# Output projection by Strassen quarters extended to all inner blocks, with a placement guard on the shared activation tiles

A Trainium2 kernel in Tile, reviewed for correctness before it was run.

## The reference

~~~python
import numpy as np
import jax
import jax.numpy as jnp
def _softmax(x, axis=-1):
    return jax.nn.softmax(x, axis=axis)
def _gelu(x):
    return jax.nn.gelu(x, approximate=True)
def _silu(x):
    return jax.nn.silu(x)
def _sigmoid(x):
    return jax.nn.sigmoid(x)
def _layernorm(x, axis=-1, eps=1e-05):
    m = jnp.mean(x, axis=axis, keepdims=True)
    v = jnp.var(x, axis=axis, keepdims=True)
    return (x - m) / jnp.sqrt(v + eps)
def _scatter_add(tgt, idx, src, axis=0):
    return tgt.at[idx].add(src)
def _segment_sum(src, seg, n):
    return jax.ops.segment_sum(src, seg, n)
kernel_name = 'mk_cond_seq_d1_seqx_r2_4bd396'
def setup_inputs(seed: int=0):
    np.random.seed(seed)
    _w = jnp.asarray
    def _rec_inputs():
        import jax
        import jax.numpy as jnp
        _rk = jax.random.key(seed)
        x = -0.0002928 + 1 * jax.random.normal(jax.random.fold_in(_rk, 1), (8, 1024, 512), jnp.float32)
        _lenS = 1024 - jax.random.randint(jax.random.fold_in(_rk, 7), (8,), 0, max(1, 1024 // 4) + 1, jnp.int32)
        _lenS2 = 1024 - jax.random.randint(jax.random.fold_in(_rk, 8), (8,), 0, max(1, 1024 // 4) + 1, jnp.int32)
        cond_1024 = 0.0061147 + 1.02565 * jax.random.normal(jax.random.fold_in(_rk, 11), (8, 512), jnp.float32)
        return (x, cond_1024)
    x, cond_1024 = _rec_inputs()
    def _L0_cond_setup():
        import jax, jax.numpy as jnp
        import numpy as np
        D = 512
        H = 16
        HD = 4 * D
        B, T = (4, 512)
        EPS = 1e-05
        def _layernorm(x, g, b):
            mu = jnp.mean(x, axis=-1, keepdims=True)
            var = jnp.mean(jnp.square(x - mu), axis=-1, keepdims=True)
            return (x - mu) * jax.lax.rsqrt(var + EPS) * g + b
        def _attention(x, Wqkv, Wproj, bproj):
            b, t, c = x.shape
            hd = c // H
            qkv = (x @ Wqkv).reshape(b, t, 3, H, hd).transpose(2, 0, 3, 1, 4)
            q, k, v = (qkv[0], qkv[1], qkv[2])
            scale = hd ** (-0.5)
            scores = jnp.einsum('bhqd,bhkd->bhqk', q, k) * scale
            causal = jnp.tril(jnp.ones((t, t), bool))
            scores = jnp.where(causal, scores, -jnp.inf)
            attn = jax.nn.softmax(scores, axis=-1)
            out = jnp.einsum('bhqk,bhkd->bhqd', attn, v)
            out = out.transpose(0, 2, 1, 3).reshape(b, t, c)
            return out @ Wproj + bproj
        key = jax.random.key(seed)
        ks = jax.random.split(key, 12)
        s = 0.02
        return {'x': jax.random.normal(ks[0], (B, T, D), jnp.float32), 'condition': jax.random.normal(ks[1], (B, D), jnp.float32), 'Wqkv': jax.random.normal(ks[2], (D, 3 * D), jnp.float32) * s, 'Wproj': jax.random.normal(ks[3], (D, D), jnp.float32) * s, 'bproj': jnp.zeros((D,), jnp.float32), 'W1': jax.random.normal(ks[4], (D, HD), jnp.float32) * s, 'b1': jnp.zeros((HD,), jnp.float32), 'W2': jax.random.normal(ks[5], (HD, D), jnp.float32) * s, 'b2': jnp.zeros((D,), jnp.float32), 'g1': jnp.ones((D,), jnp.float32), 'be1': jnp.zeros((D,), jnp.float32), 'g2': jnp.ones((D,), jnp.float32), 'be2': jnp.zeros((D,), jnp.float32), 'Wada': jax.random.normal(ks[6], (D, 6 * D), jnp.float32) * s, 'bada': jax.random.normal(ks[7], (6 * D,), jnp.float32) * s}
    _L0_cond_all = _L0_cond_setup()
    _L0_cond_in = {k: v for k, v in _L0_cond_all.items() if k in ('Wqkv', 'Wproj', 'bproj', 'W1', 'b1', 'W2', 'b2', 'g1', 'be1', 'g2', 'be2', 'Wada', 'bada')}
    del _L0_cond_all
    return {'x': x, 'cond_1024': cond_1024, 'L0_cond_Wqkv': _L0_cond_in['Wqkv'], 'L0_cond_Wproj': _L0_cond_in['Wproj'], 'L0_cond_bproj': _L0_cond_in['bproj'], 'L0_cond_W1': _L0_cond_in['W1'], 'L0_cond_b1': _L0_cond_in['b1'], 'L0_cond_W2': _L0_cond_in['W2'], 'L0_cond_b2': _L0_cond_in['b2'], 'L0_cond_g1': _L0_cond_in['g1'], 'L0_cond_be1': _L0_cond_in['be1'], 'L0_cond_g2': _L0_cond_in['g2'], 'L0_cond_be2': _L0_cond_in['be2'], 'L0_cond_Wada': _L0_cond_in['Wada'], 'L0_cond_bada': _L0_cond_in['bada']}
def reference(x, cond_1024, L0_cond_Wqkv, L0_cond_Wproj, L0_cond_bproj, L0_cond_W1, L0_cond_b1, L0_cond_W2, L0_cond_b2, L0_cond_g1, L0_cond_be1, L0_cond_g2, L0_cond_be2, L0_cond_Wada, L0_cond_bada):
    import jax
    import jax.numpy as jnp
    def _L0_cond_ref(x, condition, Wqkv, Wproj, bproj, W1, b1, W2, b2, g1, be1, g2, be2, Wada, bada):
        import jax, jax.numpy as jnp
        import numpy as np
        D = 512
        H = 16
        HD = 4 * D
        B, T = (4, 512)
        EPS = 1e-05
        def _layernorm(x, g, b):
            mu = jnp.mean(x, axis=-1, keepdims=True)
            var = jnp.mean(jnp.square(x - mu), axis=-1, keepdims=True)
            return (x - mu) * jax.lax.rsqrt(var + EPS) * g + b
        def _attention(x, Wqkv, Wproj, bproj):
            b, t, c = x.shape
            hd = c // H
            qkv = (x @ Wqkv).reshape(b, t, 3, H, hd).transpose(2, 0, 3, 1, 4)
            q, k, v = (qkv[0], qkv[1], qkv[2])
            scale = hd ** (-0.5)
            scores = jnp.einsum('bhqd,bhkd->bhqk', q, k) * scale
            causal = jnp.tril(jnp.ones((t, t), bool))
            scores = jnp.where(causal, scores, -jnp.inf)
            attn = jax.nn.softmax(scores, axis=-1)
            out = jnp.einsum('bhqk,bhkd->bhqd', attn, v)
            out = out.transpose(0, 2, 1, 3).reshape(b, t, c)
            return out @ Wproj + bproj
        mod = jax.nn.silu(condition) @ Wada + bada
        sh_a, sc_a, gt_a, sh_m, sc_m, gt_m = jnp.split(mod, 6, axis=1)
        xn = _layernorm(x, g1, be1)
        xm = xn * (1.0 + sc_a[:, None, :]) + sh_a[:, None, :]
        x = x + gt_a[:, None, :] * _attention(xm, Wqkv, Wproj, bproj)
        xn = _layernorm(x, g2, be2)
        xm = xn * (1.0 + sc_m[:, None, :]) + sh_m[:, None, :]
        h = jax.nn.gelu(xm @ W1 + b1, approximate=False)
        x = x + gt_m[:, None, :] * (h @ W2 + b2)
        return x
    x = _L0_cond_ref(x, cond_1024, L0_cond_Wqkv, L0_cond_Wproj, L0_cond_bproj, L0_cond_W1, L0_cond_b1, L0_cond_W2, L0_cond_b2, L0_cond_g1, L0_cond_be1, L0_cond_g2, L0_cond_be2, L0_cond_Wada, L0_cond_bada)
    return x
_drawn_inputs = setup_inputs
def setup_inputs(seed=0):
    import zlib
    import numpy as np
    out = dict(_drawn_inputs(seed))
    spreads = {'L0_cond_bproj': (0.0, 0.281),
     'L0_cond_b1': (0.0, 0.533),
     'L0_cond_b2': (0.0, 0.32),
     'L0_cond_g1': (1.0, 0.6),
     'L0_cond_be1': (0.0, 0.8),
     'L0_cond_g2': (1.0, 0.6),
     'L0_cond_be2': (0.0, 0.8)}
    factors = {'L0_cond_Wqkv': 3.113, 'L0_cond_Wproj': 3.082, 'L0_cond_bada': 8.0}
    for name, (base, spread) in spreads.items():
        noise = np.random.default_rng([zlib.crc32(name.encode()), seed]).standard_normal(out[name].shape)
        drawn = base * np.exp(spread * noise) if base else spread * noise
        out[name] = jnp.asarray(drawn.astype(out[name].dtype))
    for name, factor in factors.items():
        out[name] = (out[name] * factor).astype(out[name].dtype)
    return out
~~~

## The kernel before

This version passed the check below.

Parts that the change does not touch are left out, as marked.

~~~python
from contextlib import ExitStack
import concourse.bass as bass
import concourse.tile as tile
from concourse import mybir
from concourse.bass import ts
from concourse.masks import make_causal_mask, make_identity
from concourse._compat import with_exitstack
F32 = mybir.dt.float32
BF16 = mybir.dt.bfloat16
AF = mybir.ActivationFunctionType
ALU = mybir.AluOpType
AX = mybir.AxisListType
PSUM = bass.MemoryType.PSUM
H = 16
EPS = 1e-5
MASKED = -1e30
@with_exitstack
def kernel_body(
    ctx: ExitStack,
    tc: tile.TileContext,
    x: bass.AP,
    cond: bass.AP,
# ... lines 23 to 36 left out
):
    nc = tc.nc
    B, T, D = x.shape
    HD = W1.shape[1]
    P = 128
    hd = D // H
    scale = float(hd) ** -0.5
    TB = 512
    NTT = TB // P
    NHALF = T // TB
    NC = D // P
    NF = HD // P
    HPG = P // hd
    NMOD = 6 * NC
    NQ = HD // D
    HB = D // 2
    RING = 8
    const = ctx.enter_context(tc.tile_pool(name="const", bufs=1))
    wp = ctx.enter_context(tc.tile_pool(name="wp", bufs=RING))
    kvp = ctx.enter_context(tc.tile_pool(name="kvp", bufs=3))
    act = ctx.enter_context(tc.tile_pool(name="act", bufs=2))
    xrp = ctx.enter_context(tc.tile_pool(name="xrp", bufs=2))
    pp = ctx.enter_context(tc.tile_pool(name="pp", bufs=1))
    rowp = ctx.enter_context(tc.tile_pool(name="rowp", bufs=1))
    tmp = ctx.enter_context(tc.tile_pool(name="tmp", bufs=2))
    small = ctx.enter_context(tc.tile_pool(name="small", bufs=2))
    kept = ctx.enter_context(tc.tile_pool(name="kept", bufs=1, space=bass.MemoryType.DRAM))
    ps_st = ctx.enter_context(tc.tile_pool(name="ps_st", bufs=1, space=PSUM))
    ps_po = ctx.enter_context(tc.tile_pool(name="ps_po", bufs=1, space=PSUM))
    ps_l = ctx.enter_context(tc.tile_pool(name="ps_l", bufs=1, space=PSUM))
    ctx.enter_context(tc.manual_schedule())
    blocks = [(b, h) for b in range(B) for h in range(NHALF)]
    NB = len(blocks)
    now = {"PE": 0.0, "DVE": 0.0, "ACT": 0.0, "POOL": 0.0, "SP": 0.0, "DMA": 0.0}
# ... lines 71 to 73 left out
    NEVER = float("inf")
    SYNC, PIPE, SWITCH, TABLE = 100, 250, 150, 1283
    COLUMN = 0.84
    ISSUE, BEGIN, LAND = 425, 1000, 1200
# ... lines 78 to 136 left out
    banks = [ps_l.tile([P, TB], F32, tag=f"l{i}", name=f"bank_{i}") for i in range(3)]
    live = [False] * len(banks)
    BANK = "a bank"
# ... lines 140 to 179 left out
    MM = 853
    TR = 108
    def rows_of(w, i, k):
        r0 = (i * NC + k) * P
        return w[r0 : r0 + P, :]
    def quarter(w, i, kh, fh):
        r0, f0 = kh * HB, i * D + fh * HB
        if w is W2:
            r0, f0 = kh * (HD // 2) + i * HB, fh * HB
        return w[r0 : r0 + HB, f0 : f0 + HB].rearrange("(k p) n -> p k n", p=P)
    def mlp_steps(n):
        return [("u", n, i) for i in range(NQ)] + [("d", n, part) for part in range(4)]
    plan = {
        -1: [("mod", 0), ("mod", 1), ("sums", "k", 0), ("norm_columns_a",), ("at", 0)]
        + [("load_xa", 1), ("sums", "q", 0), ("k", 0), ("norm_a", 1), ("q", 0)]
        + [("sums", "v", 0), ("at", 1), ("v", 0)],
        0: [("load_xa", 2), ("preps",), ("k", 1), ("norm_a", 2), ("gates", "a"), ("q", 1)]
        + [("mod", 3), ("at", 2), ("v", 1), ("load_xr", 0), ("mod", 4), ("columns_m",), ("gates", "m")],
    }
    late = []
    for w in range(1, NB):
        n = w - 1
        m = mlp_steps(n)
        even = blocks[n][1] == 0
        rows_a = [("rows", blocks[n][0], "a")] if even else []
        rows_m = [("rows", blocks[n][0], "m")] if even else []
        own = m[:1] + ([("load_xa", w + 2)] if w + 2 < NB else []) + m[1:3]
        own += [("norm_a", w + 2)] if w + 2 < NB else []
        if w == NB - 1:
            steps = late[:2] + rows_a + [("proj", n), ("mt", n)] + late[2:]
            steps += rows_m + own + m[3:5] + [("load_xr", w)]
            late = m[5:]
        else:
            steps = late + [("v", w)] + rows_a + [("proj", n), ("mt", n), ("k", w + 1)]
            if w > 3 and blocks[w][1]:
                steps = late[:-1] + rows_a + [("proj", n), ("mt", n)] + late[-1:] + [("k", w + 1)]
            if w == 2:
                steps = late + [("v", w), ("k", w + 1)] + rows_a + [("proj", n), ("mt", n)]
            if w == 1:
                steps = rows_a + [("k", w + 1), ("proj", n), ("mt", n)]
            early_v = [("v", w + 1)] if w > 2 and not blocks[w][1] else []
            steps += early_v + [("q", w + 1)] + rows_m + own
            at = [("at", w + 2)] if w + 2 < NB else []
            if blocks[w][1] == 0:
                steps += m[3:5] + [("load_xr", w)]
                late = m[5:6] + at + m[6:]
            else:
                steps += m[3:5] + [("load_xr", w)] + m[5:6] + at
                late = m[6:]
        plan[w] = steps
    n = NB - 1
    plan[NB] = late[:-1] + [("beside", late[-1]), ("proj", n), ("mt", n)] + mlp_steps(n)
    kept_sums = {}
    column_source = {"k": (Wqkv, 1), "q": (Wqkv, 0), "v": (Wqkv, 2)}
    def by_quarters(n):
        return 0 < n < NB - 1 and (blocks[n][1])
    def source_of(step):
        kind = step[0]
        if kind == "u":
            return W1, step[-1]
        if kind == "proj":
            return Wproj, 0
        return column_source[kind]
    ORDER = ("A11", "A12", "S2", "S1", "S3", "S4", "A22")
    DOWN_ORDER = (("A11", "S1"), ("S4", "A12"), ("S2",), ("S3", "A22"))
    AT = {"A11": (0, 0), "A12": (1, 0), "A22": (1, 1)}
    FULL = {"A11": (0, 0), "A12": (1, 0), "A21": (0, 1), "A22": (1, 1)}
    RAW = ((0, 0), (1, 0), (0, 1), (1, 1))
    GATES = {"a": (2, bproj), "m": (5, b2)}
    def raw_step(step):
        return step[0] in ("k", "q", "v") and step[1] == 0
    def pieces_of(step):
        kind = step[0]
        if kind == "mod":
            return [(Wada, step[1], kh, fh) for kh, fh in RAW]
        if kind == "gates":
            return [(Wada, GATES[step[1]][0], kh, fh) for kh, fh in RAW]
        if kind == "beside":
            return pieces_of(step[1])
        if kind == "proj" and not by_quarters(step[1]):
            return [(Wproj, 0, k) for k in range(NC)]
        if kind == "d":
            return [
                (W2, i, *AT[a]) if a in AT else (W2, i, a)
                for a in DOWN_ORDER[step[2]]
                for i in range(NQ)
            ]
        if kind == "sums":
            return [(*source_of(step[1:]), kh, fh) for kh, fh in RAW]
        if raw_step(step):
            return []
        if kind in ("k", "q", "v", "u", "proj"):
            w, i = source_of(step)
            return [(w, i, *AT[a]) if a in AT else (w, i, a) for a in ORDER]
        return []
    order = [at for w in range(-1, NB + 1) for step in plan[w] for at in pieces_of(step)]
    costs = {"at": 16 * TR, "mt": 16 * TR, "gates": 4 * MM, "mod": 32 * TR}
    costs.update({kind: 14 * MM for kind in ("k", "q", "v", "u", "proj")})
    def planned_time(w):
        parts = sum(8 * MM * len(DOWN_ORDER[step[2]]) for step in plan[w] if step[0] == "d")
        return parts + sum(costs.get(step[0], 0) for step in plan[w])
    ring, used, taken = [], set(), [0]
    freed = {}
    def fetch():
        while len(ring) < len(order) and (len(ring) < RING or len(ring) - RING in used):
            i = len(ring)
            at = order[i]
            is_sum = isinstance(at[2], str)
            if is_sum and (id(at[0]), *at[1:]) not in kept_sums:
                return
            w = wp.tile([P, D], F32, tag="w", name=f"w_{i}")
# ... lines 291 to 313 left out
    cond_sb = tmp.tile([P, TB], F32, tag="y", name="cond_sb")[:B, :]
# ... lines 315 to 317 left out
    rows = tmp.tile([P, TB], F32, tag="y", name="rows")[:n_rows, :P]
# ... lines 319 to 323 left out
    O_G1, O_BE1, O_G2, O_BE2, O_BPROJ, O_B2, O_B1, O_BADA = at
    by_pe = {"a0", "a1", "m0", "m1", f"m{NB - 2}", f"m{NB - 1}"}
    Q = P // NTT
    def hat_tile(key):
        return tmp.tile([P, NTT, D], F32, tag="hat", name=f"hat_{key}", bufs=1)
    def load_x(n):
        b, h = blocks[n]
        rows = hat_tile(f"a{n}")
        written["hat free"] = NEVER
# ... lines 333 to 342 left out
    ident = const.tile([P, P], F32, tag="ident", name="ident")
    make_identity(nc, ident)
    mask = const.tile([P, P], F32, tag="mask", name="mask")
    make_causal_mask(nc, mask, MASKED)
    eps = const.tile([P, 1], F32, tag="eps", name="eps")
    nc.gpsimd.memset(eps, EPS)
    ones = const.tile([P, hd], F32, tag="ones", name="ones")
    nc.gpsimd.memset(ones, 1.0)
    minus_half = const.tile([P, NTT], F32, tag="minus_half", name="minus_half")
    nc.gpsimd.memset(minus_half, -0.5)
    minus_ones = const.tile([P, P], BF16, tag="minus_ones", name="minus_ones")
    nc.gpsimd.memset(minus_ones, -1.0)
    mcols = const.tile([P, NTT, P], BF16, tag="mcols", name="mcols")
    nc.gpsimd.memset(mcols, 0.0)
    ident_b = const.tile([P, P], BF16, tag="ident_b", name="ident_b")
    nc.vector.tensor_copy(ident_b, ident)
    cond_act = tmp.tile([P, TB], F32, tag="top", name="cond_act", bufs=1)[:B, :]
    nc.scalar.activation(cond_act, cond_sb, AF.Silu)
    warm = const.tile([P, 1], F32, tag="warm", name="warm")
# ... lines 362 to 366 left out
    condT = const.tile([P, NC, B], F32, tag="condT", name="condT")
# ... lines 368 to 370 left out
    cols = const.tile([P, n_rows], F32, tag="cols", name="cols")
    nc.vector.tensor_copy(cols, pcols)
    modT = const.tile([P, NMOD, B], F32, tag="modT", name="modT")
# ... lines 374 to 399 left out
    def norm_columns(name, shift_at, gain_at, o_g, o_b):
        gain = const.tile([P, NC, B], F32, tag=f"gain{name}", name=f"gain{name}")
        shift = const.tile([P, NC, B], F32, tag=f"shift{name}", name=f"shift{name}")
        one_plus = small.tile([P, NC, B], F32, tag="onep", name=f"onep{name}")
# ... lines 404 to 411 left out
    def gates(kind):
# ... lines 413 to 418 left out
        b_gate = tmp.tile([P, D], F32, tag="y", name=f"b_gate_{kind}")[:B, :]
        b_out = tmp.tile([P, D], F32, tag="y", name=f"b_out_{kind}")[:B, :]
# ... lines 421 to 440 left out
        for name, row in ((f"g{kind}", b_gate), (f"gb{kind}", b_out)):
            kept_rows[name] = kept.tile([B, D], F32, tag=f"kept_{name}", name=f"kept_{name}")
            nc.sync.dma_start(kept_rows[name], row)
            note_dma(200, [("gate", kind)])
    def gate_broadcasts(b, kind):
        name = f"g{kind}"
        row = rowp.tile([P, D], F32, tag=f"row{name}", name=f"row_{name}_{b}")
# ... lines 448 to 450 left out
    def bias_row(n, kind):
        b = blocks[n][0]
        row = rowp.tile([P, D], F32, tag="rowgb", name=f"row_gb{kind}_{n}")
        nc.sync.dma_start(row, kept_rows[f"gb{kind}"][b : b + 1, :].to_broadcast([P, D]))
# ... lines 455 to 496 left out
    def normalize(tiles, key, sources):
# ... lines 498 to 500 left out
        mv = small.tile([P, NTT, 2], F32, tag="mv", name=f"mv_{key}")
        rstd = small.tile([P, NTT], F32, tag="rstd", name=f"rstd_{key}")
        offset = small.tile([P, NTT], F32, tag="offset", name=f"offset_{key}")
        def statistics(t):
            st = small.tile([P, nc.vector.BN_STATS_DIM], F32, tag="st", name=f"st_{key}_{t}")
# ... lines 506 to 548 left out
    def normalize_tile(xt, key, t, source):
        mv = small.tile([P, 2], F32, tag="mv1", name=f"mv_{key}_{t}")
        rstd = small.tile([P, 1], F32, tag="rstd1", name=f"rstd_{key}_{t}")
        offset = small.tile([P, 1], F32, tag="offset1", name=f"offset_{key}_{t}")
        st = small.tile([P, nc.vector.BN_STATS_DIM], F32, tag="st", name=f"st_{key}_{t}")
        nc.vector.bn_stats(st, xt)
        nc.vector.bn_aggr(mv, st)
        note("DVE", 850, [source], [("mv", key, t)])
        nc.scalar.activation(rstd, mv[:, 1:2], AF.Sqrt, bias=eps)
        note_act(300, "sqrt", [("mv", key, t)], [("rstd", key, t)])
        written["hat", key, t] = NEVER
        def apply():
            nc.vector.reciprocal(rstd, rstd)
            nc.vector.scalar_tensor_tensor(offset, mv[:, 0:1], -1.0, rstd, ALU.mult, ALU.mult)
            note("DVE", 360, [("rstd", key, t)], [("rstd", key, t)], port=True)
            if t == 0:
                hats[key] = hat_tile(key)
            nc.scalar.activation(hats[key][:, t, :], xt, AF.Identity, bias=offset, scale=rstd)
            note_act(800, None, [("rstd", key, t)], [("hat", key, t)])
        return apply
    def turn(key, rows, xm):
        small_blocks = xm.rearrange("p c n -> p (c n)")
        by_tile = small_blocks.rearrange("p (m h t i) -> p h m t i", m=NTT, h=NC, t=NTT)
        written["blocks", key] = NEVER
        def turn_tile(t):
            into = by_tile[:, :, :, t, :]
            nc.vector.transpose(into, rows[:, t, :].rearrange("p (h m i) -> p h m i", m=NTT, i=Q))
            done = [("blocks", key)] if t == NTT - 1 else []
            note("DVE", 620, [("hat", key, t)], done)
        for t in range(NTT):
            add_job(lambda t=t: turn_tile(t), [("hat", key, t)], key[0] == "m")
        yield [("blocks", key)], []
        held = kept.tile([P, NTT * D], F32, tag=f"held_{turns[0] % 2}", name=f"held_{key}")
        turns[0] += 1
        nc.sync.dma_start(held, small_blocks)
        note_dma(2600, [("blocks", key)], [("held", key)])
        yield [("held", key)], []
        for m in range(NTT):
            some = held[:, ts(m, D)].rearrange("(a i) d -> i a d", i=Q)
            nc.sync.dma_start(rows[ts(m, Q), :, :], some)
            note_dma(1250, [("held", key)], [("turned", key)])
        yield [("turned", key)], []
    HOLDING = 8000
    turns = [0]
    def modulated(key, gain, shift, b, guards):
        for t in ("B11", "B21", "B22", "T1", "T2", "T3", "T4"):
            written[key, t] = NEVER
        turned = key not in by_pe
        if turned:
            yield [*(("hat", key, t) for t in range(NTT)), *guards], []
        else:
            yield [("hat", key, 0), *guards], [BANK]
        got = hats.pop(key)
        if key in m_tiles:
            xm, sums = m_tiles.pop(key)
        else:
            xm = act.tile([P, NC, TB], F32, tag="xm", name=f"xm_{key}")
            sums = act.tile([P, 3, 2, HB], F32, tag="t", name=f"t_{key}")
        one, two = slice(0, 2), slice(2, 4)
        left_half, right_half = slice(0, HB), slice(HB, TB)
        part = {
            "B11": xm[:, one, left_half],
            "B21": xm[:, two, left_half],
            "B22": xm[:, two, right_half],
            "T1": xm[:, one, right_half],
            "T2": sums[:, 0, :, :],
            "T3": sums[:, 1, :, :],
            "T4": sums[:, 2, :, :],
        }
        xm_of[key] = part
        at = {t: (key, t) for t in part}
        if turned:
            yield from turn(key, got, xm)
        for c in range(NC):
            if turned:
                if c:
                    yield [("turned", key)], []
                source, out = ("turned", key), xm[:, c, :].rearrange("p (a x) -> p a x", x=P)
                values = got[:, :, ts(c, P)]
                if key[0] == "m":
                    out = xm[:, c, :].rearrange("p (t a x) -> p t a x", t=2, a=NTT)
                    values = values.rearrange("p a (t x) -> p t a x", t=2)
            else:
                if c:
                    yield [("hat", key, 0)], [BANK]
                bank = lin_bank()
                source, out, values = ("l", bank), xm[:, c, :], banks[bank]
                for t in range(NTT):
                    if t:
                        yield [("hat", key, t)], []
                    nc.tensor.transpose(banks[bank][:, ts(t, P)], got[:, t, ts(c, P)], ident)
                    note_pe(TR, "whole", [("hat", key, t)], [("l", bank)])
            writes = [at["B11"], at["T1"]] if c < 2 else [at["B21"], at["B22"]]
            if sooner([source], writes, 770, 780) == "DVE":
                nc.vector.tensor_scalar(
                    out, values, gain[:, c, b : b + 1], shift[:, c, b : b + 1],
                    ALU.mult, ALU.add,
                )
                note("DVE", 770, [source], writes, port=turned)
            else:
                nc.scalar.activation(
                    out, values, AF.Identity,
                    bias=shift[:, c, b : b + 1], scale=gain[:, c, b : b + 1],
                )
                note_act(780, None, [source], writes)
            if not turned:
                live[bank] = False
            if c == NC - 1 and key[0] == "a":
                written["hat free"] = 0.0
            if c == 1:
                nc.vector.tensor_tensor(part["T1"], part["T1"], part["B11"], ALU.subtract)
                note("DVE", 700, [at["B11"], at["T1"]], [at["T1"]], port=True)
        nc.vector.tensor_tensor(part["T2"], part["B22"], part["T1"], ALU.subtract)
# ... lines 662 to 678 left out
    SUMS = (("S1", "A21", "A22", ALU.add), ("S2", "S1", "A11", ALU.subtract),
            ("S3", "A11", "A21", ALU.subtract), ("S4", "A12", "S2", ALU.subtract))
    LABEL = {id(Wqkv): "qkv", id(W1): "up", id(W2): "down", id(Wproj): "proj"}
    def keep(w, i, a, piece, reads):
        at = kept.tile([P, D], F32, tag=f"kept_{LABEL[id(w)]}_{i}_{a}", name=f"kept_{LABEL[id(w)]}_{i}_{a}")
# ... lines 684 to 686 left out
    def weight_sums(step, part):
        w, i = source_of(step)
        stage = act.tile([P, NC, TB], F32, tag="hT", name=f"sums_{step[0]}_{i}", bufs=NQ)
# ... lines 690 to 697 left out
    IN_PLACE = (("A22", "A21", "A22", ALU.add, "S1"), ("A21", "A11", "A21", ALU.subtract, "S3"),
                ("A11", "A22", "A11", ALU.subtract, "S2"), ("A12", "A12", "A11", ALU.subtract, "S4"))
    def preparation():
        todo = [(W1, i) for i in range(NQ)] + [(W2, i) for i in range(NQ)] + [(Wproj, 0)]
        loaded = []
        def load(w, i):
            stage = act.tile([P, NC, TB], F32, tag="hT", name=f"prep_{LABEL[id(w)]}_{i}", bufs=NQ)
# ... lines 705 to 743 left out
    def strassen(step, x, dest, target, row, done, settled=None):
# ... lines 745 to 779 left out
        def partial(kind):
            return tmp.tile([P, 2, HB], F32, tag=kind, name=f"{kind}_{name}", bufs=1)
# ... lines 782 to 811 left out
        def tail():
# ... lines 813 to 818 left out
            written[key] = 0.0
            done()
        written[key] = NEVER
        tail_key[0] = key
        start(tail())
    def project_T(step, store, pool, tag, done):
        n = step[1]
        if tag == "kT" and n == 3:
            dst = act.tile([P, NC, TB], F32, tag="hT", name=f"{tag}_early_{n}", bufs=NQ)
            done = lambda: start(move_k(n))
        else:
            dst = pool.tile([P, NC, TB], F32, tag=tag, name=f"{tag}_{n}")
        store[n] = dst
        yield from strassen(
# ... lines 833 to 836 left out
            False,
            done,
        )
    def project_v(step):
# ... lines 841 to 844 left out
        def valued_now():
            valued.add(n)
            written["v done", n] = 0.0
            if early:
                start(move_v(n))
        if early:
            v = act.tile([P, NTT, D], F32, tag="hT", name=f"v_early_{n}", bufs=NQ)
        else:
            v = kvp.tile([P, NTT, D], F32, tag="v", name=f"v_{n}", bufs=2)
        vs[n] = v
        yield from strassen(
            step,
            f"a{n}",
            lambda f, t: v[:, half(t, 2), half(f, HB)],
            ("v", n),
            True,
            valued_now,
        )
    def move_k(n):
        yield [("free for v", n - 1)], []
        k = kvp.tile([P, NC, TB], F32, tag="kT", name=f"kT_{n}")
        nc.sync.dma_start(k, kTs[n])
        written["kT moved", n] = now["PE"] + LANDING
        yield [("kT moved", n)], []
        kTs[n] = k
    def move_v(n):
        yield [("free for v", n)], []
        v = kvp.tile([P, NTT, D], F32, tag="v", name=f"v_{n}", bufs=2)
        nc.sync.dma_start(v, vs[n])
        written["v moved", n] = now["PE"] + LANDING
        yield [("v moved", n)], []
        vs[n] = v
    residual = {}
    y_count, y_keys = [0], {}
    def y_key(kind, new=False):
        if kind not in y_keys or new:
            y_keys[kind] = ("y", y_count[0] % 2)
            y_count[0] += 1
        return y_keys[kind]
    LANDING = 10000
    def add_to(xt, other, reads, writes, op=ALU.add):
        either(xt, xt, other, op, [*reads, *writes], writes)
    m_tiles = {}
    def project_quarters(n):
        key = f"p{n}"
        for t in range(NTT):
            written["hat", f"m{n}", t] = NEVER
        written["row", "gbm", n] = NEVER
        yield [("attended", n), ("xr begun", n)], []
        attT = qTs[n]
        one, two = slice(0, 2), slice(2, 4)
        left_half, right_half = slice(0, HB), slice(HB, TB)
        part = {
            "B11": attT[:, one, left_half],
            "B12": attT[:, one, right_half],
            "B21": attT[:, two, left_half],
            "B22": attT[:, two, right_half],
        }
        xm_of[key] = part
        at = {t: (key, t) for t in ("B11", "B12", "B21", "B22", "T1", "T2", "T3", "T4")}
        for t in part:
            written[at[t]] = written.get(("att", n), 0.0)
        for t in ("T1", "T2", "T3", "T4"):
            written[at[t]] = NEVER
        def sums_of():
            yield [("v done", n + 1)], []
            xm = act.tile([P, NC, TB], F32, tag="xm", name=f"xm_m{n}")
            sums = act.tile([P, 3, 2, HB], F32, tag="t", name=f"t_m{n}")
            m_tiles[f"m{n}"] = xm, sums
            part["T1"] = xm[:, one, left_half]
            part.update({f"T{i + 2}": sums[:, i, :, :] for i in range(3)})
            for out, a, b in (("T1", "B12", "B11"), ("T2", "B22", "T1")):
                nc.vector.tensor_tensor(part[out], part[a], part[b], ALU.subtract)
                note("DVE", 700, [at[a], at[b]], [at[out]], port=True)
            for out, a, b in (("T3", "T2", "B11"), ("T4", "B21", "T2")):
                either(part[out], part[a], part[b], ALU.subtract, [at[a], at[b]], [at[out]])
        start(sums_of())
        def settled(f, t, bank, ps, other, reads, last):
            for _ in range(2):
                if pool_jobs:
                    pool_jobs.pop(0)[0]()
            c = half(f, HB)
            gate = gate_rows["ga"][:, c].unsqueeze(1).to_broadcast([P, 2, HB])
            y = tmp.tile([P, 2, HB], F32, tag="y", name=f"y_{n}_{f}_{t}", bufs=2)
            ky = y_key("proj", True)
            if other is None:
                combine_out(y, bank, ps, gate, [("row", "ga")], [ky], ALU.mult, last=last)
            else:
                combine_out(y, bank, ps, other, reads, [ky], last=last)
                add_to(y, gate, [("row", "ga")], [ky], ALU.mult)
            keys = [("xr", n, 2 * t), ("xr", n, 2 * t + 1)]
            add_to(residual[n][:, half(t, 2), c], y, [ky], keys)
        def next_row():
            yield ["rowgb free"], []
            bias_row(n, "m")
        def done():
            run_pool_jobs(True)
            start(next_row())
            normalize(residual[n], f"m{n}", [("xr", n, t) for t in range(NTT)])
        yield from strassen(("proj", n), key, None, None, True, done, settled)
    def project_out(n):
        if by_quarters(n):
            yield from project_quarters(n)
            return
        at = take(NC)
        yield [("attended", n), ("xr begun", n)], []
        attT = qTs[n]
        tiles = [residual[n][:, t, :] for t in range(NTT)]
        last = n == NB - 1
        begun = []
        def begin(t):
            bank = yield from accumulate(
                [(attT[:, c, ts(t, P)], piece(at[c])) for c in range(NC - 1)], [("att", n)], False
            )
            begun.append(bank)
        for t, xt in enumerate(tiles):
            if pool_jobs and not last:
                pool_jobs.pop(0)[0]()
            if last:
                while len(begun) <= max(t, 1):
# ... lines 965 to 976 left out
            y = tmp.tile([P, D], F32, tag="y", name=f"y_{n}_{t}", bufs=2)
# ... lines 978 to 1000 left out
    def up(step):
# ... lines 1002 to 1014 left out
        if (n, q) == (0, 0):
            yield ["prepared up"], []
        if (n, q) == (NB - 1, 0):
            yield [("down done", n - 1)], []
        written["g", n, q] = NEVER
        hT = act.tile([P, NC, TB], F32, tag="hT", name=f"hT_{n}_{q}", bufs=NQ)
# ... lines 1021 to 1037 left out
    def some_rows(of, n, t):
        b, h = blocks[n]
        rows = of[b, h * TB + 2 * t * P : h * TB + (2 * t + 2) * P, :]
        return rows.rearrange("(t p) d -> p t d", p=P)
# ... lines 1042 to 1051 left out
    def load_xr(n):
        if n > 1:
            yield [("stored", n - 2)], []
        xr = xrp.tile([P, NTT, D], F32, tag="xr", name=f"xr_{n}")
# ... lines 1056 to 1070 left out
    def down(n, part):
# ... lines 1072 to 1110 left out
        def last_product(u3, next_pieces):
# ... lines 1112 to 1114 left out
            xr = residual[n]
            b, h = blocks[n]
            for m in range(2):
                nc.vector.tensor_tensor(u3[:, m, :], u3[:, m, :], gate, ALU.mult)
                nc.vector.tensor_tensor(xr[:, m, c], xr[:, m, c], u3[:, m, :], ALU.add)
                note("DVE", 800, [key("u3")], [("xr", n, m)])
            for m in range(2):
# ... lines 1122 to 1133 left out
                y = tmp.tile([P, HB], F32, tag="y", name=f"y_last_{m}")
# ... lines 1135 to 1141 left out
        def stage(kind, tag, bufs=1):
            return tmp.tile([P, 2, HB], F32, tag=tag, name=f"{kind}_d_{n}", bufs=bufs)
# ... lines 1144 to 1178 left out
        else:
# ... lines 1180 to 1185 left out
            store(n, 1)
            if n == NB - 1:
                yield from last_product(u3, next_pieces=[next(at) for _ in range(NQ)])
                return
# ... lines 1190 to 1195 left out
            for q in range(NQ):
                hTs.pop((n, q))
            written["down done", n] = 0.0
    def perform(step):
        kind = step[0]
# ... lines 1201 to 1215 left out
        elif kind == "at":
            n = step[1]
            guards = [("m used", n - 3)] if n > 2 else [("v done", 0)] if n == 2 else []
            start(modulated(f"a{n}", *columns_of["a"], blocks[n][0], guards))
        elif kind == "beside":
            start(perform(step[1]))
        elif kind == "sums":
            sum_weights(step[1:])
        elif kind == "mt":
            n = step[1]
            guards = [("v done", n + 1)]
            start(modulated(f"m{n}", *columns_of["m"], blocks[n][0], guards))
        elif kind == "k":
            if step[1] != 3:
# ... lines 1230 to 1318 left out
    TRIANGLE = [[0], [1, 3], [2]]
    groups = [(n, g) for n in range(NB) for g in range(NC)]
    def score_units(n, g):
        h = blocks[n][1]
        whole = [[(qt, kh, 0, TB, g)] for kh in range(h) for qt in range(NTT)]
        for tri in TRIANGLE:
# ... lines 1325 to 1335 left out
    def weight_units(n, g):
        h = blocks[n][1]
        whole = [[(k, 0, TB, g)] for k in range(h * NTT)]
        for tri in TRIANGLE:
# ... lines 1340 to 1358 left out
    def keys_of(n, kh):
        return kTs[n - blocks[n][1] + kh]
    def diagonals(parts, sc):
        if parts[-1][4] == parts[0][4]:
# ... lines 1363 to 1365 left out
    def scores(n, g, parts):
        h = blocks[n][1]
        for gg in {part[4]: None for part in parts}:
            if (n, gg) not in maxima:
                maxima[n, gg] = small.tile([P, 2, NTT, HPG], F32, tag="mx", name=f"mx_{n}_{gg}")
# ... lines 1371 to 1381 left out
    def scores_by_heads(n, g, parts, reads):
        h = blocks[n][1]
        for some in (range(HPG - 1), range(HPG - 1, HPG)):
            step_aside(reads, [BANK])
# ... lines 1386 to 1411 left out
    def scores_at_once(n, g, parts, reads):
        h = blocks[n][1]
        step_aside(reads, ["st"])
        sc = ps_st.tile([P, HPG, TB], F32, tag="st", name=f"sc_{n}_{g}_{parts[0][0]}_{parts[0][1]}")
# ... lines 1416 to 1437 left out
    def split_maxima(n, g, h):
# ... lines 1439 to 1442 left out
        rest = small.tile([P, NTT, HPG], F32, tag="rest", name=f"rest_{n}_{g}")
# ... lines 1444 to 1459 left out
    def maxima_rows():
        while rows_due:
# ... lines 1462 to 1472 left out
            row = tmp.tile([P, TB], BF16, tag="mrow", name=f"mrow_{n}_{g}")
# ... lines 1474 to 1480 left out
    def weights_T(n, g, parts):
        h = blocks[n][1]
        qT = qTs[n]
        reads = [("qT", n), ("kT", n)] + [("mrow", n, gg) for gg in {part[3] for part in parts}]
        step_aside(reads, ["st"])
        st = ps_st.tile([P, HPG, TB], F32, tag="st", name=f"st_{n}_{g}_{parts[0][0]}")
# ... lines 1487 to 1512 left out
        pT = pp.tile([P, HPG, TB], F32, tag=f"p{slot}", name=f"pT_{n}_{g}_{parts[0][0]}")
# ... lines 1514 to 1530 left out
    def weigh(n, g, parts, pT, slot, last):
        h = blocks[n][1]
        reads = [("p", slot), ("v", n - h + parts[-1][0] // NTT)]
        step_aside(reads, ["po"] if parts[0][0] == 0 else [])
        if parts[0][0] == 0:
            outs[n, g] = ps_po.tile([P, TB], F32, tag="o", name=f"po_{n}_{g}")
# ... lines 1537 to 1550 left out
    def finish(n, g):
# ... lines 1552 to 1566 left out
        top = tmp.tile([P, TB], F32, tag="top", name=f"top_{n}_{g}", bufs=1)
        rec = tmp.tile([P, TB], F32, tag="rec", name=f"rec_{n}_{g}", bufs=1)
# ... lines 1569 to 1593 left out
        def quotient():
            invert(3)
            if n == NB - 1 and g == NC - 2:
                nc.vector.tensor_tensor(qTs[n][:, g, :], top, rec, ALU.mult)
                note("DVE", 700, [kr, "top"], [("att", n)], port=True)
# ... lines 1599 to 1622 left out
    def attend():
        previous = None
        for n in range(NB):
            h = blocks[n][1]
            slots = []
            mine = sum(exp_need(parts) for g in range(NC) for parts in weight_units(n, g))
# ... lines 1629 to 1659 left out
                    add_weights(n, g, [part for part in parts if part[3] == g], pT, slot)
                previous = (n, g, parts, pT, slot, k == n_slots - 1)
                if (n, g, k) == (0, NC - 1, n_slots - 1):
                    next_scores()
                    close(*previous)
                    previous = None
                while unit_at[0] < upto:
                    ns = score_need(*units[unit_at[0]])
                    next_scores()
                    if h == 0:
                        run_excursions(1)
                    pace(ns)
                if previous is None:
                    maxima_rows()
        return previous
    def close(n, g, parts, pT, slot, last):
        until(lambda: n - blocks[n][1] + parts[-1][0] // NTT in valued)
        own, other = [[part for part in parts if (part[3] == g) == of] for of in (True, False)]
        weigh(n, g, own, pT, slot, last)
        if other:
            shared[n, g + 1] = other, pT, slot
        elif parts[0][0] > 0 and (n, g) != first_end:
            free_p.append(slot)
        if parts[0][0] == 0:
            totals[n, g] = (pT, slot)
            if (n, g) in shared:
                more, pT, slot = shared.pop((n, g))
                weigh(n, g, more, pT, slot, False)
                add_weights(n, g, more, pT, slot)
                if (n, g) != first_end:
                    free_p.append(slot)
        if last:
            finish(n, g)
    def next_scores():
        until(lambda: units[unit_at[0]][0] in projected)
        scores(*units[unit_at[0]])
        unit_at[0] += 1
    def pace(ns):
        stream["due"] += ns * stream["rate"]
    def exp_need(parts):
        used = parts[-1][1] + parts[-1][2]
        return 600 + 900 * used / TB
    def score_need(n, g, parts):
        ns = 300 + sum(100 + 2100 * w / TB for _, _, _, w, _ in parts)
        return ns + (150 + 550 * len(parts) if parts[0][1] == blocks[n][1] else 0)
    needs = sum(exp_need(parts) for n in range(NB) for g in range(NC) for parts in weight_units(n, g))
    needs += sum(score_need(*unit) for unit in units)
    for n in range(NB):
        written["attended", n] = NEVER
        written["v done", n] = NEVER
        written["stored", n] = NEVER
        written["down done", n] = NEVER
        written["xr begun", n] = NEVER
        written["m used", n] = NEVER
        if n > 1:
            written["free for v", n] = NEVER
        if n > 2:
            written["free for k", n] = NEVER
    for t in range(NTT):
        written["att", NB - 1, t] = NEVER
    normalize(x_pre.pop(0), "a0", [("x", "a0")] * NTT)
    run_jobs(True)
    open_main([-1], 1.0)
    until(lambda: 0 in projected)
    for _ in range(len(TRIANGLE)):
        next_scores()
    maxima_rows()
    next_scores()
    until(lambda: main[0] is None)
    alone[0] = False
    open_main(range(NB + 1), 1.0)
    open_unit = attend()
    alone[0] = True
    margin[0] = 0
    run_excursions()
    run_jobs(True)
    written["attended", NB - 1] = 0.0
    close(*open_unit)
    run_jobs(True)
    drain()
_INS = [
    "x",
    "cond_1024",
    "L0_cond_Wqkv",
    "L0_cond_Wproj",
    "L0_cond_bproj",
    "L0_cond_W1",
    "L0_cond_b1",
    "L0_cond_W2",
    "L0_cond_b2",
    "L0_cond_g1",
    "L0_cond_be1",
    "L0_cond_g2",
    "L0_cond_be2",
    "L0_cond_Wada",
    "L0_cond_bada",
]
_OUTS = [((8, 1024, 512), "float32")]
def kernel(**inputs):
    import numpy as _np
    import concourse.bacc as _bacc
    import concourse.tile as _tile
    from concourse import mybir as _mybir
    from concourse.bass_utils import run_bass_kernel_spmd as _run
    nc = _bacc.Bacc("TRN2", target_bir_lowering=False, num_devices=1)
    arrays, args = {}, []
    for name in _INS:
        a = _np.ascontiguousarray(inputs[name])
        arrays[f"in_{name}_dram"] = a
        args.append(
            nc.dram_tensor(
# ... lines 1771 to 1773 left out
    for i, (shape, dtype) in enumerate(_OUTS):
        dt = _mybir.dt.from_np(_np.dtype(dtype))
        args.append(nc.dram_tensor(f"out_{i}_dram", shape, dt, kind="ExternalOutput").ap())
# ... lines 1777 to 1782 left out
~~~

## The change

The output projection of a block can run as seven Strassen products over quarter matrices instead of plain tile-by-tile accumulation. Until now only the odd blocks did so. The change lets every block except the first and the last take that path, saving PE time on the even blocks. Because the quarter path takes block n's `xm` and `t` tiles early, for its operand sums, a new `placed` mark makes it wait until block n+2's attention input has taken its own tiles.

~~~diff
--- before.py
+++ after.py
@@ -231,9 +231,9 @@
     plan[NB] = late[:-1] + [("beside", late[-1]), ("proj", n), ("mt", n)] + mlp_steps(n)
     kept_sums = {}
     column_source = {"k": (Wqkv, 1), "q": (Wqkv, 0), "v": (Wqkv, 2)}
     def by_quarters(n):
-        return 0 < n < NB - 1 and (blocks[n][1])
+        return 0 < n < NB - 1
     def source_of(step):
         kind = step[0]
         if kind == "u":
             return W1, step[-1]
@@ -603,8 +603,10 @@
             xm, sums = m_tiles.pop(key)
         else:
             xm = act.tile([P, NC, TB], F32, tag="xm", name=f"xm_{key}")
             sums = act.tile([P, 3, 2, HB], F32, tag="t", name=f"t_{key}")
+        if key[0] == "a":
+            written["placed", int(key[1:])] = 0.0
         one, two = slice(0, 2), slice(2, 4)
         left_half, right_half = slice(0, HB), slice(HB, TB)
         part = {
             "B11": xm[:, one, left_half],
@@ -906,9 +908,9 @@
             written[at[t]] = written.get(("att", n), 0.0)
         for t in ("T1", "T2", "T3", "T4"):
             written[at[t]] = NEVER
         def sums_of():
-            yield [("v done", n + 1)], []
+            yield [("v done", n + 1), *([("placed", n + 2)] if n + 2 < NB else [])], []
             xm = act.tile([P, NC, TB], F32, tag="xm", name=f"xm_m{n}")
             sums = act.tile([P, 3, 2, HB], F32, tag="t", name=f"t_m{n}")
             m_tiles[f"m{n}"] = xm, sums
             part["T1"] = xm[:, one, left_half]
@@ -1710,8 +1712,9 @@
         written["stored", n] = NEVER
         written["down done", n] = NEVER
         written["xr begun", n] = NEVER
         written["m used", n] = NEVER
+        written["placed", n] = NEVER
         if n > 1:
             written["free for v", n] = NEVER
         if n > 2:
             written["free for k", n] = NEVER
~~~

## The check

The check is the build for the chip, then a run in the instruction-level simulator with its race detector on. The run must end, and the outputs must be finite and agree with the reference within bounds. The ways it can end:

A. it passes
B. a data race: two accesses to the same memory (SBUF, PSUM or DRAM) that nothing orders, a PSUM bank conflict among them
C. a semaphore race: a wait that different increments can meet, or an increment or clear that is not ordered with a wait and can change what the wait sees
D. deadlock or hang: instructions wait on each other for ever, whether the build finds the cycle, the simulator stops, or the run times out
E. NaN or inf turns up in an output or on the way
F. wrong values: finite, but they differ from the reference by more than the check allows
G. a read of memory that was never written or still holds another tile's data, or an access out of bounds
H. the build refuses the kernel: no space, an operand or instruction that the hardware rules do not allow, or a check of the builder such as low-precision accumulation
I. the chip stops the program with an error

## The review, before the run

The kernel is emitted under `tc.manual_schedule()`. The main fault to fear is therefore a tile whose first write is emitted while its slots are held by tiles whose last reads come later. The blocks that change path are n = 2, 4, ..., 14.

**Weight ring.** `order` is built from `pieces_of`, which tests the same `by_quarters`. Each even projection now lists seven pieces instead of four. Block 1 already used the `Wproj` sums in window 2, so they exist before block 2 needs them. Safe.

**`xm` and `t`, two slots each.**
- Before proj n the holders are a{n+1} and m{n-1}.
- a{n+2} waits for `("m used", n-1)`, and those up steps belong to window n.
- m{n} waits for `("v done", n+1)`. For even n ≥ 4, v n+1 is emitted in window n ahead of q n+1, so `v done` alone does not free a{n+1}. q n+1 still precedes proj n in the main stream, so the slot is free by then.
- Safe in either order.

**The `placed` mark.** It is set to NEVER for all n before `open_main([-1], 1.0)`, and to 0.0 in `modulated` for every `a` key. `at n+2` is always planned before `proj n`: in window n for odd n, in `late` for even n. For n = 14 the guard is dropped by `n + 2 < NB`. No cycle here.

**Layouts.** m14 is in `by_pe`, and m1 already combined quarters with the PE transpose. Odd blocks from 3 on combined quarters with the turned path. Nothing shown in the layout depends on parity. The strides, shapes and fp32 numerics are those of the odd blocks.

**Gate and bias rows.** `rows_a` still precedes proj for even n. The previous reader of `rowga` is proj n-1, a window earlier. `next_row` waits for `"rowgb free"`. Safe as far as shown.

**Hat, one slot.** a{n+2} holds the hat until `written["hat free"] = 0.0`. For even n from 4 to 12 there is less work between `at n+2` and the m{n} normalisation than for odd n. Correctness rests on a wait for `"hat free"` in the omitted part of `normalize`. Probably present.

**Strassen partials against the down stages: the least trusted place.** `strassen` allocates `tmp.tile([P, 2, HB], F32, tag=kind, ..., bufs=1)`. `down` allocates `tmp.tile([P, 2, HB], F32, tag=tag, name=f"{kind}_d_{n}", bufs=bufs)`, also with one buffer by default. Its tag is separate from its kind, which suggests that it borrows other steps' tags.

For odd windows above 3 the plan is `late[:-1] + rows_a + [("proj", n), ("mt", n)] + late[-1:]`. In window 5 that is d1, at 6, d2 of block 3, then proj 4, mt 4, then d3 of block 3. Window 15 does the same with proj 14 between d2 and d3 of block 13.

`DOWN_ORDER` leaves `S3` and `A22` for d3, so the running sum of `A11` and `S2` products must live across proj 4. The `S1` product probably lives across it too. Each is 2 KiB per partition.

Previously the projection in that gap was always plain and used only `y`. The end of the plan also puts a plain projection, block 15, beside d3. No other main step that calls `strassen` falls between two down parts. Now seven products with one-buffer partials run there.

If one tag is shared, proj 4's partial waits for block 3's down stage. That stage is last read in d3, which is emitted after proj 4. The cycle closes in the build.

**Is sharing likely?** Estimated KiB per partition:
- ring 16, kT 24, v 16, qT 16, xm 16, t 12, hT 32, xr 16
- p about 24, rows 6, hat 8, y 4, top, rec and mrow 6, constants and small about 6

That is about 202 of the 208 KiB that the Trainium skill's "SBUF — State Buffer" page gives as usable. Two private sets of three 2 KiB partials need 12 KiB and would not fit. The `qT` and `p` counts are inferred, so this is not proof. `placed` does not touch these tags.

Block 2 (window 3, unsplit) would escape, so the first failure would be at proj 4.

Races and semaphores come from Tile's tracking, and the new path adds no hand-made synchronisation.

A 0.36, B 0.02, C 0.01, D 0.52, E 0.01, F 0.03, G 0.02, H 0.02, I 0.01

Forecast: D

## The result

The version deadlocked.

~~~text
DeadlockException: Deadlock detected!
Tile u2_proj_4_12401 (needed by I-12402, InstTensorTensor from kernel.py::166) is waiting for a slot of tag 'u2' of pool 'tmp' (bufs=1); all of that tag's slots are held by u2_d_3_12333.
If the tiles on a line above must be live at the same time, raise bufs= for their tag or give some of them another tag.
  line 1780, in kernel: with _tile.TileContext(nc) as tc:
~~~

## The repair

A later version passed the same check. Against the failing version:

~~~diff
--- before.py
+++ after.py
@@ -226,19 +226,19 @@
             else:
                 steps += m[3:5] + [("load_xr", w)] + m[5:6] + at
                 late = m[6:]
         plan[w] = steps
     n = NB - 1
     plan[NB] = late[:-1] + [("beside", late[-1]), ("proj", n), ("mt", n)] + mlp_steps(n)
     kept_sums = {}
     column_source = {"k": (Wqkv, 1), "q": (Wqkv, 0), "v": (Wqkv, 2)}
     def by_quarters(n):
-        return 0 < n < NB - 1
+        return 0 < n < NB - 1 and (n==2)
     def source_of(step):
         kind = step[0]
         if kind == "u":
             return W1, step[-1]
         if kind == "proj":
             return Wproj, 0
         return column_source[kind]
     ORDER = ("A11", "A12", "S2", "S1", "S3", "S4", "A22")
     DOWN_ORDER = (("A11", "S1"), ("S4", "A12"), ("S2",), ("S3", "A22"))
~~~

## Why

**The fault.** The line is `return 0 < n < NB - 1`. It sends the projections of the even inner blocks through `strassen`. The plan runs most of those projections in the middle of another block's down projection.

Both use the same single-buffer slot. `strassen` allocates its partials with `tag=kind, name=f"{kind}_{name}", bufs=1`. `down` allocates its stages with `tag=tag, name=f"{kind}_d_{n}", bufs=bufs`, default `bufs=1`. The call sites are left out, but the tool names tag `u2` of pool `tmp` with `bufs=1`, wanted by `u2_proj_4_12401` and held by `u2_d_3_12333`.

**Order in the code.**
- There are 16 blocks, and `blocks[n][1]` is 1 for odd n. `mlp_steps(n)` is u0 to u3, then d0 to d3.
- Window 4 works on block 3. It emits `m[3:5]`, which is u3 and d0, and leaves `late = m[5:6] + at + m[6:]`: d1, `at 6`, d2, d3.
- Window 5 satisfies `w > 3 and blocks[w][1]`. Its steps begin `late[:-1] + rows_a + [("proj", n), ("mt", n)] + late[-1:]`, so d1, `at 6`, d2 of block 3, then proj 4 and mt 4, then d3 of block 3.

The holder, block 3's `u2`, therefore comes first and the waiter, proj 4's `u2`, second. `DOWN_ORDER` leaves `S3` and `A22` for d3. `SUMS` is the Winograd form of Strassen, in which the sum of the A11 and S2 products is added to the S3 product. That running sum is complete after d2 and read in d3. The name `u2` fits it, though the lines that read it are left out.

**The cycle.** Proj 4's first write to `u2`, I-12402, waits for the slot. The slot is released after the holder's last read in d3. Under `tc.manual_schedule()` d3 stays behind proj 4, so the release never comes.

**Why not earlier.** Odd blocks 1 to 13 run their projection in even windows, whose steps begin with the whole of `late`. Block 2 is projected in window 3, which also starts with all of `late`. Block 4 is the first to meet the split. The even blocks 6 to 12 have the same order, and window 15 puts proj 14 between d2 and d3 of block 13.

**The repair.** `0 < n < NB - 1 and (n==2)` returns the even blocks 4 to 14 to the plain path, which does not call `strassen` in the lines shown. This removes the overlap of the two `u2` tiles. It cures the fault by giving up most of the extension; it does not make the interleaved order work.

The same condition also takes odd blocks 1 to 13 off the quarter path. The message does not ask for that, since the earlier version passed with them on it. A narrower condition, `(n == 2 or blocks[n][1])`, should avoid this cycle too (not run). The `placed` lines stay in the repaired version and have no part in the message.

**Not settled.** The evidence does not show whether other tags would collide after `u2`, or whether a second `u2` buffer fits. Moving d3 ahead of the projection for even blocks is another route (not run).

## On a chip

No program reached a chip, because the build raised the exception as the `TileContext` closed. If the same waits were emitted in that order, the engine that runs I-12402 would wait for a read that the code emits later. If that read is queued behind the wait, or needs work that is, this is a real hang and not merely a checker's objection. This rests on the tool message and the plan's order; it was not run.

## The review in hindsight

The review was right in letter, place and first block. The deciding step was expanding the plan for window 5: "d1, at 6, d2 of block 3, then proj 4, mt 4, then d3 of block 3", set beside the two `bufs=1` allocators in `tmp`. It also found that the sum of the A11 and S2 products must live across the projection, and that block 2 would escape.

The link it could not read was the shared tag, since `down`'s call sites are left out. It supported that with an SBUF estimate of about 202 of 208 KiB. The estimate rests on inferred counts for `qT` and `p`, as the review says, and no run confirms it. The message settles the sharing directly.

## What to carry to other kernels

When a step is switched to a path that allocates more temporaries, list where the schedule places that step and which tiles are live there. A single-buffer tag shared by two routines works only while one finishes with the tile before the other first writes it. Expand the schedule for every trip that newly takes the path: here the projections of odd blocks 1 to 13 and of block 2 do not fall between two parts of a down projection, while those of the even blocks 4 to 14 do.
